# Two-layer relative-position attention with a gated four-expert MLP, eight images

A Trainium2 kernel in raw Bass, and a series of changes to it. Each change is traced through the code, then its result is given.

The kernel takes eight images through two attention layers of six heads, processed as three head pairs, and a gated MLP of four experts. Each engine runs its own instruction stream: the Tensor engine fills two slots of `psT` and two banks of `psS`, the Scalar engine does exponentials, logarithms, `Gelu` and copies, the Vector engine does maxima, norms and sums, Pool does some elementwise steps, and the sync queue moves data through DRAM scratch. The list `MIX` interleaves the expert work of one image with the preparation of the next. Semaphores order everything: `INCS` lists the increments each stage makes, and `upto` turns an iteration, a stage and a local count into the absolute value that a wait needs.

## The inputs

The reference program's inputs, by name, type and shape:

~~~text
x: float32 [8, 32, 32, 96]
L0_conv_qkv_w: float32 [96, 288]
L0_conv_qkv_b: float32 [288]
L0_conv_proj_w: float32 [96, 96]
L0_conv_proj_b: float32 [96]
L0_conv_rel_pos_h: float32 [63, 16]
L0_conv_rel_pos_w: float32 [63, 16]
L1_attn_w_attn: float32 [96, 288]
L1_attn_w_proj: float32 [96, 96]
L1_ffn_gate_w: float32 [96, 4]
L1_ffn_gate_b: float32 [4]
L1_ffn_w1: float32 [4, 96, 384]
L1_ffn_b1: float32 [4, 384]
L1_ffn_w2: float32 [4, 384, 96]
L1_ffn_b2: float32 [4, 96]
~~~

## The kernel

This version passes the check below. Parts that the changes do not touch are left out, as marked.

~~~python
from contextlib import ExitStack
import concourse.bass as bass
from concourse import mybir
F32 = mybir.dt.float32
F32R = mybir.dt.float32r
BF16 = mybir.dt.bfloat16
ALU = mybir.AluOpType
ACT = mybir.ActivationFunctionType
AX = mybir.AxisListType.X
B, HS, WS, C = 8, 32, 32, 96
T = HS * WS
NH, HD = 6, 16
P = 128
NT = T // P
HALF = 512
NC = T // HALF
PAIRS = NH // 2
NE, HID = 4, 384
HJ = HID // P
GROUP = C // 32
SCALE = HD ** -0.5
BIG = 1.0e30
WIN = 2 * HS - 1
GN_EPS, LN_EPS, GATE_EPS = 1e-5, 1e-5, 1e-9
REL_STEP = 4
REL_FILLS = HS // REL_STEP
ATT_FILLS = NH * NT
Q_SLOTS = (0, 0, 1, 1, 0, 2)
K_SLOTS = (0, 1, 0, 1, 2, 0)
C_ID, C_GRP, C_TIE, C_S1, C_S2, C_END = 0, 128, 224, 240, 241, 242
STAGES = ("p_gn", "p_qkv0", "gn", "attn1", "p_rel", "lead", "turn", "attn0", "qkv0", "attn0b", "norm", "mix")
LEAD = 8
def max_cols(layer, t, kc):
    return max(0, min(HALF, (t + 1) * P - kc * HALF)) if layer else HALF
def max_steps(layer, heads):
    return [(h, t, kc) for h in heads for t in range(NT) for kc in range(NC) if max_cols(layer, t, kc)]
MAX_STEPS = {"attn0": max_steps(0, range(2, NH)), "attn1": max_steps(1, range(2, NH)), "lead": max_steps(0, range(2))}
PER_PAIR = [len(MAX_STEPS[s]) // (PAIRS - 1) for s in ("attn0", "attn1")]
LEAD_EARLY = 8
MAXES = [("max", i) for i in range(2 * NT)]
MIX = ([("val0", 0), ("val0", 1)] + [("rel", g) for g in range(6)]
       + [("ln", 0), ("gate", 0), ("up", 0), ("up", 1), ("den", 0), ("down", 0), ("up", 2), ("rel", 6), ("down", 1), ("res", 0),
          ("up", 3), ("down", 2), ("rel", 7), ("up", 4), ("down", 3), ("nrm", 0), ("back", 0), ("up", 5), ("down", 4),
          ("up", 6), ("tr", 0), ("down", 5), ("up", 7), ("qk", 0), ("qk", 1), ("down", 6), ("val", 0), ("lev", 0), ("val", 1),
          ("back", 1), ("up", 8), ("down", 7), ("up", 9), ("down", 8), ("up", 10), ("back", 2), ("down", 9)]
       + MAXES[:2] + [("up", 11)] + MAXES[2:4] + [("down", 10)] + MAXES[4:6] + [("down", 11)] + MAXES[6:8] + [("back", 3)]
       + MAXES[8:])
def there(stage, kind):
    if stage in ("p_gn", "p_qkv0", "p_rel"):
        return kind == "first"
    if stage in ("gn", "qkv0", "rel"):
        return kind in ("first", "second", "body")
    if stage in ("attn1", "turn", "norm", "a"):
        return kind != "first"
    return kind != "last"
def parts(kind):
    return [p for p in ("rel", "a", "next_mix") if there(p, kind)]
def part_of(what):
    return "a" if what[0] in ("up", "down", "back", "gate") else "rel" if what[0] in ("rel", "val0") else "next_mix"
def steps(stage, kind):
    return [x for x in MIX if part_of(x) in parts(kind)]
def fills(stage, kind):
    return [x for x in steps(stage, kind) if x[0] in ("up", "rel", "max", "res", "tr", "qk", "val", "val0")]
def by_act(what):
    return what[0] in ("up", "tr", "val", "val0")
_ATT = {"attn0": 1, "attn1": 1}
_PROJ = {"norm": 1, "next_mix": 1}
_DEN = {"turn": 1, "next_mix": 1}
_GN = {"p_gn": 1, "gn": 1}
_QKV0 = {"p_qkv0": 1, "qkv0": 1}
_LEVELS = {"p_qkv0": 2, "qkv0": 2, "next_mix": 2}
_NORMS = {**_GN, **_PROJ}
INCS = {
    "xt_in": {"gn": 16}, "x0_in": {"attn0": 16}, "out_done": {"a": 16},
    "gstat": _GN, "xnt_gn": _GN,
    "var_ready": _NORMS, "ln_var": _NORMS, "rs0": _NORMS,
    "t_full": {"p_qkv0": 4, "attn1": ATT_FILLS, "p_rel": REL_FILLS, "attn0": 2 * NT, "qkv0": 2,
               "attn0b": ATT_FILLS - 2 * NT, "rel": REL_FILLS + 2, "a": NE * HJ, "next_mix": 6 + 2 * NT},
    "s_full": {**{s: len(m) for s, m in MAX_STEPS.items()}, "norm": 4, "a": 2 * NE},
    "m_full": {"attn1": PAIRS, "lead": 1, "attn0": PAIRS - 1, "a": 1},
    "gsum_full": _GN, "gsum_free": _GN,
    "y_full": {"a": NE},
    "o_free": {s: PAIRS for s in _ATT},
    "lvl1": _LEVELS, "lvl2": _LEVELS, "lvl3": {"p_qkv0": 2, "qkv0": 2, "next_mix": 1},
    "lvl3_k1": {"next_mix": 1}, "wide3": {"p_qkv0": 2, "qkv0": 2},
    "spill_q": {"p_qkv0": 32, "qkv0": 32, "next_mix": 16}, "spill_k": {"p_qkv0": 32, "qkv0": 32, "next_mix": 16},
    "qr_in": {"p_qkv0": 96, "qkv0": 96}, "ab_in": {"p_qkv0": 384, "qkv0": 384},
    "l1_in": {"next_mix": 192}, "l1_first": {"next_mix": 192},
    "rel_lead": {"p_rel": 2 * REL_FILLS, "rel": 2 * REL_FILLS},
    "rowmax": {"attn1": PAIRS - 1, "lead": 1, "attn0": PAIRS - 1},
    "negmax_in": {"attn1": 16 * PAIRS, "lead": 16, "attn0": 16 * (PAIRS - 1)},
# ... lines 92 to 96 left out
    "pool_chain": {"turn": 4},
    "dve_chain": {"p_gn": 8, "gn": 8, "norm": 8, "a": 12, "next_mix": 10},
}
for _r in "tsmy":
    INCS[f"{_r}_free"] = dict(INCS[f"{_r}_full"])
INCS["ta_free"] = {"p_qkv0": 2, "rel": 2, "a": NE * HJ, "next_mix": 3}
INCS["t_free"] |= {"p_qkv0": 2, "rel": REL_FILLS, "a": 0, "next_mix": 3 + 2 * NT}
START = 2
def kind_of(it):
    if it is None:
        return "first"
    return "body" if not isinstance(it, int) else {0: "second", B - 2: "pre"}.get(it, "last")
def incs(sem, stage, kind):
    table = INCS[sem]
    if stage == "mix":
        return sum(table.get(p, 0) for p in parts(kind))
    return table.get(stage, 0) if there(stage, kind) else 0
def before(sem, stage, kind):
    return sum(incs(sem, s, kind) for s in STAGES[:STAGES.index(stage)])
def total(sem, kind):
    return before(sem, "mix", kind) + incs(sem, "mix", kind)
PER = {s: total(s, "body") for s in INCS}
def upto(sem, it, stage, n):
    kind = kind_of(it)
    here = START + before(sem, stage, kind) + n
    if it is None:
        return here
    here += total(sem, "first")
    if kind == "second":
        return here
    if kind == "last":
        return here + total(sem, "second") + (B - 3) * PER[sem] + total(sem, "pre")
    return it * PER[sem] + (total(sem, "second") - PER[sem] + here)
def att_t(layer, n):
    return ("attn0b", n - 2 * NT) if layer == 0 and n >= 2 * NT else (f"attn{layer}", n)
def att_m(layer, p):
    return ("attn1", p) if layer else ("attn0", p - 1) if p else ("lead", 0)
def next_layer0(it):
    return kind_of(it) in ("first", "second", "body")
def next_lead(it):
    return kind_of(it) != "last"
def t_slot(stage, n):
    return n % 2
def s_bank(stage, n):
    return n % 2
def q_from(layer, kt):
    return kt * P if layer else 0
def build(nc, x_tok, x_t, consts, hots, masks, w_qkv0, b_qkv0, w_p0, b_p0, rel_h, rel_w, w_qkv1, w_p1, gate_w, gate_b,
          w1, b1, w2, b2, out):
    with ExitStack() as ctx:
        def sb(name, shape, dt=F32):
            return ctx.enter_context(nc.sbuf_tensor(name, shape, dt))
        def ps(name, shape):
            return ctx.enter_context(nc.psum_tensor(name, shape, F32))
        sems = {n: ctx.enter_context(nc.semaphore(n)) for n in INCS}
# ... lines 152 to 195 left out
        const_in = ctx.enter_context(nc.semaphore("const_in"))
        setup = ctx.enter_context(nc.semaphore("setup"))
        first_x = ctx.enter_context(nc.semaphore("first_x"))
# ... lines 199 to 258 left out
        scr = nc.dram_tensor("scr", [C, 2, 3, T], BF16).ap()
        scr32 = nc.dram_tensor("scr32", [C, 4, T], F32).ap()
        scr_d = scr.rearrange("(h d) s l t -> d s l h t", d=HD)
        scr1 = nc.dram_tensor("scr1", [C, 2, 3, T], BF16).ap()
# ... lines 263 to 281 left out
            def fill_slots(dst, src_d, s, slots, heads, done):
                for n, l in enumerate(slots):
                    sp.dma_start(dst[n * HD:(n + 1) * HD, heads, :], src_d[:, s, l, heads]).then_inc(done, 16)
            def gather(it, layer, p):
                sp.wait_ge(o_free, upto("o_free", it, f"attn{layer}", p + 1))
                for hh in range(2):
                    for c in range(NC):
                        h, j = 2 * p + hh, 32 * (2 * hh + c)
                        rows, cols = slice(h * HD, (h + 1) * HD), slice(c * HALF, (c + 1) * HALF)
                        sp.dma_start(au[rows, cols], ot[j:j + HD, p, :]).then_inc(au_in, 16)
                        sp.dma_start(lb[rows, cols], ot[j + HD:j + 2 * HD, p, :]).then_inc(au_in, 16)
# ... lines 293 to 301 left out
            def spill_k0(it, st):
                sp.wait_ge(wide3, upto("wide3", it, st, 2))
                sp.dma_start(scr32[:, 2:4], qb_raw[0:C, 2:4, :]).then_inc(spill_k, 16)
                sp.wait_ge(spill_k, upto("spill_k", it, st, 32))
            def operands0(heads):
                fill_slots(qa, scr_d, 0, Q_SLOTS[:4], heads, ab_in)
                fill_slots(ka, scr_d, 1, K_SLOTS[:4], heads, ab_in)
                for n in range(2):
                    rows = slice(64 + n * HD, 64 + (n + 1) * HD)
                    sp.dma_start(qb_raw[rows, heads, :], scr32_d[:, n, heads]).then_inc(ab_in, 16)
                    sp.dma_start(kb_raw[rows, heads, :], scr32_d[:, 3 - n, heads]).then_inc(ab_in, 16)
# ... lines 313 to 323 left out
            def load_x(row):
                sp.dma_start(xg[0:C, :], x_t[row]).then_inc(xt_in, 16)
            def attention1(it):
                if next_layer0(it):
                    load_x(it + 2)
                for p in range(PAIRS):
                    gather(it, 1, p)
# ... lines 331 to 344 left out
            def store(it, row):
                sp.wait_ge(y_free, upto("y_free", it, "mix", NE))
                sp.dma_start(out[row], x2[:, :, :]).then_inc(out_done, 16)
# ... lines 348 to 371 left out
        def _(pe):
            mm = nc.tensor.matmul
            def take_t(it, stage, n):
                pe.wait_ge(t_free, upto("t_free", it, stage, n - 1))
                return psT[:, t_slot(stage, n), :]
            def take_mixed(it, stage, what):
                all_fills = fills(stage, kind_of(it))
                n = all_fills.index(what)
                until = all_fills[:n - 1] if n >= 2 else []
                act = len([x for x in until if by_act(x)])
                if until and by_act(until[-1]):
                    pe.wait_ge(ta_free, upto("ta_free", it, stage, act))
                else:
                    pe.wait_ge(t_free, upto("t_free", it, stage, len(until) - act))
                return psT[:, t_slot(stage, n), :]
            def qk(layer, o, s):
                k, w, x = C + 1 - layer, wqkv[layer], (xg, xnt)[layer]
                for c in range(NC):
                    last = mm(o[0:C, c * HALF:(c + 1) * HALF], w[0:k, s * C:(s + 1) * C],
                              x[0:k, c * HALF:(c + 1) * HALF], start=True, stop=True)
                last.then_inc(t_full, 1)
            def val(layer, o, half):
                k, w, x = C + 1 - layer, wqkv[layer], (xg, xnt)[layer]
                for i in range(4):
                    t = 4 * half + i
                    last = mm(o[:, i * C:(i + 1) * C], x[0:k, t * P:(t + 1) * P], w[0:k, 2 * C:3 * C],
                              start=True, stop=True)
                last.then_inc(t_full, 1)
# ... lines 400 to 409 left out
            def max_scores(it, st, fill):
                h, t, kc = MAX_STEPS[st][fill]
                layer = 1 if st == "attn1" else 0
                n = max_cols(layer, t, kc)
                pe.wait_ge(s_free, upto("s_free", it, st, fill - 1))
                bank = psS[:, s_bank(st, fill), :]
                q, k, rows = ((qa, ka, P), (qr, kr, C))[layer]
# ... lines 417 to 422 left out
            def transpose_max(it, layer, p):
                ms, n = att_m(layer, p)
                if layer == 1 and p == 0:
                    pe.wait_ge(t_free, upto("t_free", it, ms, 0))
                else:
                    pe.wait_ge(rowmax, upto("rowmax", it, ms, p if layer else n + 1))
                pe.wait_ge(m_free, upto("m_free", it, ms, n))
                mm(psM[0:2 * NT, 0:P], mrow[:, p % 2, :], ident, is_transpose=True, start=True,
                   stop=True).then_inc(m_full, 1)
            def attention(it, layer):
# ... lines 433 to 471 left out
                for p in range(PAIRS):
# ... lines 473 to 479 left out
                    if next_q:
                        next_qkv(it, "qkv0", n)
                    if layer == 0:
                        pe.wait_ge(negmax_in, upto("negmax_in", it, st, 16 * p))
                    else:
                        pe.wait_ge(negmax_in, upto("negmax_in", it, st, 16 * (p + 1)))
                    for kt in range(NT):
                        for hh in range(2):
                            scores(p, kt, hh)
                            if hh == 1 and kt >= 1:
                                values(p, kt - 1)
                            for stage, fill in ahead[cut[2 * kt + hh]:cut[2 * kt + hh + 1]]:
                                if stage == "lead" and fill == 0:
                                    pe.wait_ge(ab_in, upto("ab_in", it, "lead", 0))
                                max_scores(it, stage, fill)
                        if kt == 1 and layer == 1 and p == 1 and next_layer0(it):
                            group_means(it, "gn")
                        if kt == NT - 2 and p + 1 < PAIRS:
                            transpose_max(it, layer, p + 1)
                        elif kt == NT - 2 and lead:
                            transpose_max(it, 0, 0)
                        if layer == 0 and p == PAIRS - 1 and it is not None:
                            if kt == 1:
                                res_norm(it)
# ... lines 504 to 506 left out
            def res_norm(it):
                pe.wait_ge(att_ready, upto("att_ready", it, "turn", 1))
                for b in range(NC):
                    pe.wait_ge(s_free, upto("s_free", it, "norm", b - 1))
                    for i in range(4):
                        t = 4 * b + i
                        last = mm(psS[:, b, i * C:(i + 1) * C], att[0:C, t * P:(t + 1) * P], wp[1][:, :], start=True,
                                  stop=True)
                    last.then_inc(s_full, 1)
            def tr_norm(it):
                pe.wait_ge(xn_tok_ready, upto("xn_tok_ready", it, "norm", 1))
                for b in range(NC):
                    pe.wait_ge(s_free, upto("s_free", it, "norm", b + 1))
                    for i in range(4):
                        last = mm(psS[0:C, b, i * P:(i + 1) * P], xn_tok[:, 4 * b + i, :], ident, is_transpose=True,
                                  start=True, stop=True)
                    last.then_inc(s_full, 1)
            def res(it, stage, layer):
                k = C + 1 - layer
                pe.wait_ge(att_ready, upto("att_ready", it, stage, 1))
                o = take_mixed(it, stage, ("res", layer))
                for t in range(NT):
                    a = (t // 4) * HALF + (t % 4) * C
                    last = mm(o[:, a:a + C], att[0:k, t * P:(t + 1) * P], wp[layer][0:k, :], start=True, stop=True)
                last.then_inc(t_full, 1)
            def tr(it, stage, layer):
                pe.wait_ge(xn_tok_ready, upto("xn_tok_ready", it, stage, 1))
                o = take_mixed(it, stage, ("tr", layer))
                for t in range(NT):
                    last = mm(o[0:C, t * P:(t + 1) * P], xn_tok[:, t, :], ident, is_transpose=True, start=True,
                              stop=True)
                last.then_inc(t_full, 1)
            def gate_scores(it):
                pe.wait_ge(s_free, upto("s_free", it, "mix", 0))
                pe.wait_ge(m_free, upto("m_free", it, "mix", 0))
                for t in range(NT):
                    last = mm(psM[:, t * NE:(t + 1) * NE], xf[:, t * P:(t + 1) * P], gw[:, :], start=True, stop=True)
                last.then_inc(m_full, 1)
            def up(it, stage, n):
                o, (x, j) = take_mixed(it, stage, ("up", n)), divmod(n, HJ)
                a = x * HID + j * P
                for c in range(NC):
                    last = mm(o[:, c * HALF:(c + 1) * HALF], w1s[:, a:a + P], xf[:, c * HALF:(c + 1) * HALF],
                              start=True, stop=True)
                last.then_inc(t_full, 1)
            def down(it, stage, n):
                x, j = divmod(n, HJ)
                if j == 0:
                    pe.wait_ge(s_free, upto("s_free", it, stage, 2 * x))
                fs = fills(stage, kind_of(it))
                written = len([f for f in fs[:fs.index(("up", n)) + 1] if by_act(f)])
                pe.wait_ge(ta_free, upto("ta_free", it, stage, written))
                for c in range(NC):
                    last = mm(psS[0:C, c, :], w2s[:, n, :], hbuf[:, n % 4, c * HALF:(c + 1) * HALF], start=j == 0,
                              stop=j == HJ - 1)
                    if j == HJ - 1:
                        last.then_inc(s_full, 1)
                    elif c == NC - 1:
                        last.then_inc(h_used, 1)
            def back(it, stage, x):
                i = x
                pe.wait_ge(s_free, upto("s_free", it, stage, 2 * i + 2))
                pe.wait_ge(y_free, upto("y_free", it, stage, i))
                if i == 0:
                    pe.wait_ge(m_free, upto("m_free", it, stage, 1))
                    pe.wait_ge(o_free, upto("o_free", it, stage, 0))
                for t in range(NT):
# ... lines 574 to 576 left out
            def first_maxima(it, stage, i):
                o, (h, t) = take_mixed(it, stage, ("max", i)), divmod(i, NT)
                q, k, rows, layer = qr, kr, C, 1
                for c in range(NC):
                    n = max_cols(layer, t, c)
                    if not n:
                        continue
                    diagonal = layer == 1 and n < HALF or (t + 1) * P == (c + 1) * HALF and layer == 1
                    last = mm(o[:, c * HALF:c * HALF + n], q[0:rows, h, t * P:(t + 1) * P],
                              k[0:rows, h, c * HALF:c * HALF + n], start=True, stop=not diagonal)
                    if diagonal:
                        last = mm(o[:, c * HALF + n - P:c * HALF + n], ident_b[:, :], mask_q[:, :], start=False,
                                  stop=True)
                last.then_inc(t_full, 1)
            def mix(it):
                for what, n in steps("mix", kind_of(it)):
                    if what == "gate":
                        gate_scores(it)
                    elif what == "val0":
                        val(0, take_mixed(it, "mix", (what, n)), n)
                    elif what == "rel":
                        if n == 0:
                            pe.wait_ge(qr_in, upto("qr_in", it, "mix", 0))
                        bias(take_mixed(it, "mix", (what, n)), n)
                    elif what == "up":
                        up(it, "mix", n)
                    elif what == "down":
                        down(it, "mix", n)
                    elif what == "back":
                        back(it, "mix", n)
                    elif what == "res":
                        res(it, "mix", n)
                    elif what == "tr":
                        tr(it, "mix", n)
                    elif what == "qk":
                        if n == 0:
                            fs = fills("mix", kind_of(it))
                            written = len([f for f in fs[:fs.index(("tr", 0)) + 1] if by_act(f)])
                            pe.wait_ge(ta_free, upto("ta_free", it, "mix", written))
                        qk(1, take_mixed(it, "mix", ("qk", n)), n)
# ... lines 617 to 622 left out
            def group_means(it, st):
                pe.wait_ge(gstat, upto("gstat", it, st, 1))
                mm(psM[0:C, 256:258], group, gst[:, :], start=True, stop=True).then_inc(gsum_full, 1)
            def next_qkv(it, st, first=None):
                def maxima(a, b):
                    for fill in range(first + a, first + b) if first is not None else ():
                        max_scores(it, "attn0", fill)
                pe.wait_ge(xnt_gn, upto("xnt_gn", it, "gn" if st == "qkv0" else "p_gn", 1))
                qk(0, take_t(it, st, 0), 0)
                maxima(0, 2)
# ... lines 633 to 669 left out
        def rel_views(dst, base, g, o):
            o = o.rearrange("p (i r) -> p i r", r=256)[:, :, 0:NH * HS]
            r = slice(REL_STEP * g, REL_STEP * (g + 1))
            return ((dst[base:base + HS].rearrange("p h (a b) -> p a h b", b=WS)[:, r],
                     o[0:HS].rearrange("p i (h b) -> p i h b", h=NH)),
                    (dst[base + HS:base + 2 * HS].rearrange("p h (a b) -> p h a b", b=WS)[:, :, :, r],
                     o[HS:2 * HS].rearrange("p i (h a) -> p h a i", h=NH)))
        @block.scalar
        def _(act):
            A = nc.scalar.activation
            def rstd_guess(it, stage, v, lnv, y):
                act.wait_ge(var_ready, upto("var_ready", it, stage, 1))
                A(lnv, v, ACT.Ln).then_inc(ln_var, 1)
                act.wait_ge(ln_var, upto("ln_var", it, stage, 1))
                A(y, lnv, ACT.Exp, scale=-0.5).then_inc(rs0, 1)
            def exp_table():
                nc.scalar.preload_act_table_set("natural_log_exp_and_others")
            def levels_a(it, stage, layer, s):
                n = s if layer == 0 else fills(stage, kind_of(it)).index(("qk", s))
                if s == 0:
                    act.wait_ge(spill_q, upto("spill_q", it, stage, 0))
                    act.wait_ge(spill_k, upto("spill_k", it, stage, 0))
                act.wait_ge(t_full, upto("t_full", it, stage, n + 1))
                A(split[:, s, 0, :], psT[0:C, t_slot(stage, n), :], ACT.Copy, scale=(1.0, SCALE)[s]).then_inc(lvl1, 1)
            def keep_values(it, stage, layer, b):
                n = 2 + b if stage == "p_qkv0" else fills(stage, kind_of(it)).index(("val" if layer else "val0", b))
                act.wait_ge(t_full, upto("t_full", it, stage, n + 1))
                A(vs[layer][:, 4 * b:4 * b + 4, :, 0:HD],
                  psT[:, t_slot(stage, n), 0:4 * C].rearrange("p (t h d) -> p t h d", t=4, h=NH),
                  ACT.Copy).then_inc(ta_free, 1)
            def levels_b(it, stage, layer, s):
                freed = s + 1
                if layer == 1:
                    fs = fills(stage, kind_of(it))
                    freed = len([f for f in fs[:fs.index(("qk", s)) + 1] if not by_act(f)])
                act.wait_ge(t_free, upto("t_free", it, stage, freed))
                A(split[:, s, 1, :], res_of[s][0:C, :], ACT.Copy).then_inc(lvl2, 1)
            def levels_c(it, stage, s):
                act.wait_ge(lvl1, upto("lvl1", it, stage, s + 1))
                A(wide[:, 2 * s, :], split[:, s, 0, :], ACT.Copy)
                act.wait_ge(lvl3, upto("lvl3", it, stage, s + 1))
                A(wide[:, 2 * s + 1, :], split[:, s, 2, :], ACT.Copy).then_inc(wide3, 1)
            def neg_max(it, layer, p):
                ms, n = att_m(layer, p)
                act.wait_ge(m_full, upto("m_full", it, ms, n + 1))
                act.wait_ge(negmax_in, upto("negmax_in", it, ms, 16 * max(p - 1, 0) if layer else 0))
                A(negm[layer][:, p % 2, :], psM[0:2 * NT, 0:P], ACT.Copy, scale=-1.0).then_inc(m_free, 1)
                act.wait_ge(m_free, upto("m_free", it, ms, n + 1))
                row = (qb_raw, qr)[layer][C:C + 1, 2 * p:2 * p + 2, :]
                act.dma_start(row.rearrange("o h (t q) -> o (h t) q", q=P),
                              negm_raw[layer][:, p % 2, :]).then_inc(negmax_in, 16)
            def attention(it, layer):
                st = f"attn{layer}"
                def evacuate(p):
                    if layer == 0 and p == 0 and it is not None:
                        act.wait_ge(att_ready, upto("att_ready", it, "attn0", 0))
                    act.wait_ge(p_used, upto("p_used", it, st, 2 * NT * (p + 1)))
                    act.wait_ge(au_in, upto("au_in", it, st, 0))
                    A(ot[:, p, :], psO, ACT.Copy).then_inc(o_free, 1)
                if layer == 1:
                    neg_max(it, 1, 0)
                    exp_table()
                for p in range(PAIRS):
                    next_q = layer == 0 and next_layer0(it)
                    if next_q and p == 1:
                        for s in range(2):
                            levels_a(it, "qkv0", 0, s)
                    for kt in range(NT):
                        for hh in range(2):
                            n = (p * NT + kt) * 2 + hh
                            ts, m = att_t(layer, n)
                            act.wait_ge(t_full, upto("t_full", it, ts, m + 1))
                            act.wait_ge(p_used, upto("p_used", it, st, max(n - 3, 0)))
                            q0 = q_from(layer, kt)
                            A(probs[:, n % 4, q0:T], psT[:, t_slot(ts, m), q0:T], ACT.Exp).then_inc(t_free, 1)
                        if kt == 0 and p >= 1:
                            evacuate(p - 1)
                        if kt == NT - 2 and p + 1 < PAIRS:
                            neg_max(it, layer, p + 1)
                        elif kt == NT - 2 and layer == 1 and next_lead(it):
                            neg_max(it, 0, 0)
                        if kt == 1 and p == 1 and layer == 1 and next_layer0(it):
                            rstd_guess(it, "gn", gm[:, 3:4], gm[:, 4:5], gm[:, 5:6])
                        if kt == 2 and p == 0 and layer == 0 and it is not None:
                            den(it, "turn")
                        if layer == 0 and p == PAIRS - 1 and it is not None and kt == 2:
                            rstd_guess(it, "norm", sm[:, 5, :], sm[:, 6, :], sm[:, 7, :])
                        if next_q and p == 1 and kt in (0, 1):
                            levels_b(it, "qkv0", 0, kt)
                        if next_q and p == 1 and kt == 3:
                            levels_c(it, "qkv0", 0)
                        if next_q and p == 2 and kt == 1:
                            levels_c(it, "qkv0", 1)
                evacuate(PAIRS - 1)
            def den(it, stage):
                act.wait_ge(au_in, upto("au_in", it, stage, 0))
                act.wait_ge(lvl3, upto("lvl3", it, stage, 0))
                A(il[:, :], lb[:, :], ACT.Ln).then_inc(lnl, 1)
                act.wait_ge(lnl, upto("lnl", it, stage, 1))
                A(il[:, :], il[:, :], ACT.Exp, scale=-1.0).then_inc(il0, 1)
            def rel(it, stage, g, fill):
                if g == 0:
                    act.wait_ge(spill_q, upto("spill_q", it, stage, 0))
                    act.wait_ge(spill_k, upto("spill_k", it, stage, 0))
                act.wait_ge(t_full, upto("t_full", it, stage, fill + 1))
                rows, cols = rel_views(qa, 64, g, psT[:, t_slot(stage, fill), :])
                A(rows[0], rows[1], ACT.Copy).then_inc(rel_lead, 1)
                A(cols[0], cols[1], ACT.Copy).then_inc(rel_lead, 1)
            def tr(it, stage, layer):
                n = fills(stage, kind_of(it)).index(("tr", layer))
                act.wait_ge(t_full, upto("t_full", it, stage, n + 1))
                A(xnt[0:C, :], psT[0:C, t_slot(stage, n), :], ACT.Copy).then_inc(ta_free, 1)
            def gelu(it, stage, n):
                fill = fills(stage, kind_of(it)).index(("up", n))
                used = n - 4
                done = used // HJ
                if done >= 0 and used % HJ == HJ - 1:
                    act.wait_ge(s_full, upto("s_full", it, stage, 2 * (done + 1)))
                elif done >= 0:
                    act.wait_ge(h_used, upto("h_used", it, stage, (HJ - 1) * done + used % HJ + 1))
                act.wait_ge(t_full, upto("t_full", it, stage, fill + 1))
                A(hbuf[:, n % 4, :], psT[:, t_slot(stage, fill), :], ACT.Gelu).then_inc(ta_free, 1)
            def expert_out(it, stage, x):
                i = x
                act.wait_ge(y_full, upto("y_full", it, stage, i))
                for c in range(NC):
                    act.wait_ge(s_full, upto("s_full", it, stage, 2 * i + c + 1))
                    A(yt[:, c * HALF:(c + 1) * HALF], psS[0:C, c, :], ACT.Identity,
                      bias=b2s[:, x:x + 1]).then_inc(s_free, 1)
            def mix(it):
                for what, n in steps("mix", kind_of(it)):
                    if what == "gate":
                        act.wait_ge(gate_max_ready, upto("gate_max_ready", it, "mix", 1))
                        A(g4[:, 1], g4[:, 0], ACT.Exp).then_inc(gate_exp_ready, 1)
                    elif what == "val0":
                        keep_values(it, "mix", 0, n)
                    elif what == "rel":
                        rel(it, "mix", n, fills("mix", kind_of(it)).index((what, n)))
                    elif what == "up":
                        gelu(it, "mix", n)
                    elif what == "down" and n % HJ == HJ - 1:
                        expert_out(it, "mix", n // HJ)
                    elif what == "ln":
                        den(it, "mix")
                    elif what == "nrm":
                        exp_table()
                        rstd_guess(it, "mix", sm[:, 5, :], sm[:, 6, :], sm[:, 7, :])
                    elif what == "tr":
                        tr(it, "mix", n)
                    elif what == "qk":
                        levels_a(it, "mix", 1, n)
                    elif what == "val":
                        keep_values(it, "mix", 1, n)
                    elif what == "lev":
                        for s in range(2):
                            levels_b(it, "mix", 1, s)
            act.wait_ge(const_in, 16 * len(loads))
            act.wait_ge(setup, n_setup)
            exp_table()
            rstd_guess(None, "p_gn", gm[:, 3:4], gm[:, 4:5], gm[:, 5:6])
            for s in range(2):
                levels_a(None, "p_qkv0", 0, s)
            for b in range(2):
                keep_values(None, "p_qkv0", 0, b)
            for s in range(2):
                levels_b(None, "p_qkv0", 0, s)
            for s in range(2):
                levels_c(None, "p_qkv0", s)
            for g in range(REL_FILLS):
                rel(None, "p_rel", g, g)
            rstd_guess(None, "gn", gm[:, 3:4], gm[:, 4:5], gm[:, 5:6])
            neg_max(None, 0, 0)
# ... lines 842 to 853 left out
            attention(B - 1, 1)
            den(B - 1, "turn")
            rstd_guess(B - 1, "norm", sm[:, 5, :], sm[:, 6, :], sm[:, 7, :])
            mix(B - 1)
        @block.gpsimd
        def _(pool):
            def level3(it, stage):
                for s in range(1 if stage == "mix" else 2):
                    pool.wait_ge(lvl2, upto("lvl2", it, stage, s + 1))
                    nc.gpsimd.tensor_tensor(split[:, s, 2, :], res_of[s][0:C, :], split[:, s, 1, :],
                                            ALU.subtract).then_inc(lvl3, 1)
            def den(it):
                g = nc.gpsimd
                pool.wait_ge(il0, upto("il0", it, "turn", 1))
                g.tensor_tensor(lb[:, :], lb[:, :], il[:, :], ALU.mult).then_inc(pool_chain, 1)
                pool.wait_ge(pool_chain, upto("pool_chain", it, "turn", 1))
                g.tensor_tensor(lb[:, :], lb[:, :], il[:, :], ALU.mult).then_inc(pool_chain, 1)
                g.tensor_tensor(att[0:C, :], il[:, :], il[:, :], ALU.add).then_inc(pool_chain, 1)
                pool.wait_ge(pool_chain, upto("pool_chain", it, "turn", 3))
                g.tensor_tensor(il[:, :], att[0:C, :], lb[:, :], ALU.subtract).then_inc(pool_chain, 1)
                pool.wait_ge(pool_chain, upto("pool_chain", it, "turn", 4))
                g.tensor_tensor(att[0:C, :], il[:, :], au[:, :], ALU.mult).then_inc(att_ready, 1)
            level3(None, "p_qkv0")
            level3(None, "qkv0")
            level3(None, "mix")
            den(0)
            level3(0, "qkv0")
            level3(0, "mix")
            with pool.Fori(1, B - 2) as it:
# ... lines 883 to 889 left out
        def _(dve):
            V = nc.vector
            done = [0]
            def ready(ins):
                done[0] += 1
                ins.then_inc(setup, 1)
                dve.wait_ge(setup, done[0])
# ... lines 897 to 920 left out
            def link(it, stage, ins):
                key = (kind_of(it), stage)
                count[key] = count.get(key, 0) + 1
                ins.then_inc(dve_chain, 1)
                dve.wait_ge(dve_chain, upto("dve_chain", it, stage, count[key]))
            def newton(it, stage, v, y, tmp, out):
                dve.wait_ge(rs0, upto("rs0", it, stage, 1))
                link(it, stage, V.tensor_tensor(tmp, y, y, ALU.mult))
                link(it, stage, V.tensor_tensor(tmp, tmp, v, ALU.mult))
                link(it, stage, V.tensor_scalar(tmp, tmp, -0.5, 1.5, ALU.mult, ALU.add))
                link(it, stage, V.tensor_tensor(out, y, tmp, ALU.mult))
# ... lines 932 to 965 left out
            def maxima(it, st, fills):
                layer = 1 if st == "attn1" else 0
                for fill in fills:
# ... lines 969 to 971 left out
                    V.reduce_max(mx[layer][:, p % 2, (h % 2) * NT + t, kc:kc + 1],
                                 psS[:, s_bank(st, fill), 0:max_cols(layer, t, kc)], AX).then_inc(s_free, 1)
                    if (fill + 1) % PER_PAIR[layer] == 0:
                        dve.wait_ge(s_free, upto("s_free", it, st, fill + 1))
                        dve.wait_ge(m_full, upto("m_full", it, st, max(p - 1, 0)))
                        V.tensor_tensor(mrow[:, p % 2, :], mx[layer][:, p % 2, :, 0], mx[layer][:, p % 2, :, 1],
                                        ALU.max).then_inc(rowmax, 1)
            def den(it, st):
                dve.wait_ge(il0, upto("il0", it, st, 1))
                link(it, st, V.tensor_tensor(lb[:, :], lb[:, :], il[:, :], ALU.mult))
                link(it, st, V.scalar_tensor_tensor(out=il[:, :], in0=lb[:, :], scalar=2.0, in1=il[:, :],
                                                op0=ALU.subtract, op1=ALU.mult))
                V.scalar_tensor_tensor(out=att[0:C, :], in0=il[:, :], scalar=-1.0, in1=au[:, :], op0=ALU.mult,
                                       op1=ALU.mult).then_inc(att_ready, 1)
            def res(it, st, layer):
                old, new = ((x0, x1), (x1, x2))[layer]
                new_b, old_b = (x[:, :, :].rearrange("p (b t) c -> p b (t c)", b=NC) for x in (new, old))
# ... lines 989 to 996 left out
                else:
                    dve.wait_ge(out_done, upto("out_done", it, st, 0))
                    for b in range(NC):
                        dve.wait_ge(s_full, upto("s_full", it, st, b + 1))
                        V.tensor_tensor(new_b[:, b], psS[:, b, 0:4 * C], old_b[:, b], ALU.add).then_inc(s_free, 1)
                    dve.wait_ge(s_free, upto("s_free", it, st, 2))
                for t in range(NT):
                    ins = V.bn_stats(st6[:, t, :], new[:, t, :])
# ... lines 1005 to 1014 left out
                V.tensor_scalar(sm[:, 5, :], sm[:, 4, :], LN_EPS, None, ALU.add).then_inc(var_ready, 1)
            def nrm(it, st, layer):
                new = (x1, x2)[layer]
                newton(it, st, sm[:, 5, :], sm[:, 7, :], sm[:, 9, :], sm[:, 10, :])
                for t in range(NT):
                    ins = V.tensor_scalar(xn_tok[:, t, :], new[:, t, :], sm[:, 8, t:t + 1], sm[:, 10, t:t + 1],
                                          ALU.subtract, ALU.mult)
                ins.then_inc(xn_tok_ready, 1)
# ... lines 1023 to 1026 left out
                def over(row):
                    return row.unsqueeze(2).to_broadcast([P, NT, NE])
# ... lines 1029 to 1049 left out
            def first_maxima(it, st, n):
                fill = fills(st, kind_of(it)).index(("max", n))
                cols = (n % NT + 1) * P
                if n == 0:
                    dve.wait_ge(m_full, upto("m_full", it, st, 0))
                dve.wait_ge(t_full, upto("t_full", it, st, fill + 1))
                V.reduce_max(mrow[:, 0, n:n + 1], psT[:, t_slot(st, fill), 0:cols], AX).then_inc(t_free, 1)
# ... lines 1057 to 1065 left out
            def norm(it):
                res(it, "norm", 1)
                nrm(it, "norm", 1)
                for b in range(NC):
                    dve.wait_ge(s_full, upto("s_full", it, "norm", 2 + b + 1))
                    V.tensor_copy(xf[0:C, b * HALF:(b + 1) * HALF], psS[0:C, b, :]).then_inc(s_free, 1)
            def rel(it, stage, g, fill):
                o = psT[:, t_slot(stage, fill), :]
                views = zip(rel_views(qa, 64, g, o), rel_views(qb, 0, g, o))
                for i, (lead, rest) in enumerate(views):
                    dve.wait_ge(rel_lead, upto("rel_lead", it, stage, 2 * g + i + 1))
                    ins = V.tensor_tensor(rest[0], rest[1], lead[0], ALU.subtract)
                ins.then_inc(t_free, 1)
# ... lines 1079 to 1164 left out
def _hots(np):
    key = np.arange(T)
    return np.concatenate([key[None, :] // WS == np.arange(HS)[:, None],
                           key[None, :] % WS == np.arange(WS)[:, None]]).astype(np.float32)
def _masks(np):
    i, j = np.arange(P)[:, None], np.arange(P)[None, :]
    return np.concatenate([np.where(j > i, -BIG, 0), np.where(i > j, -BIG, 0)], 1).astype(np.float32)
def kernel(x, L0_conv_qkv_w, L0_conv_qkv_b, L0_conv_proj_w, L0_conv_proj_b, L0_conv_rel_pos_h, L0_conv_rel_pos_w,
# ... lines 1173 to 1176 left out
    def table(r):
        return np.tile(np.asarray(r)[::-1].T, (len(K_SLOTS), 1))
# ... lines 1179 to 1193 left out
    args = [nc.dram_tensor(n, a.shape, mybir.dt.from_np(a.dtype), kind="ExternalInput").ap()
            for n, a in arrays.items()]
    out = nc.dram_tensor("out", (B, P, NT, C), F32, kind="ExternalOutput").ap()
# ... lines 1197 to 1201 left out
~~~

## The check

Each version is built for the chip and then run in the instruction-level simulator with its race detector on. The run must end, and the outputs must be finite and agree with the reference within bounds. A version can fail by a data race (a PSUM bank conflict among them), a semaphore race, a deadlock, NaN or inf, wrong values, a read of memory that it has not written, or a refusal by the build. The simulator fills memory that was never written with NaN and refuses most reads of bytes that still belong to an earlier tile.

## Change 1, to the kernel above

~~~diff
--- before.py
+++ after.py
@@ -734,6 +734,8 @@
                     if next_q and p == 1:
                         for s in range(2):
                             levels_a(it, "qkv0", 0, s)
+                        for b in range(2):
+                            keep_values(it, "qkv0", 0, b)
                     for kt in range(NT):
                         for hh in range(2):
                             n = (p * NT + kt) * 2 + hh
~~~

Inside layer 0's attention, at pair 1, the change has the Scalar engine call `keep_values(it, "qkv0", 0, b)` for both halves, right after the two `levels_a` calls. Two things are to be checked: whether the `psT` slots read there hold value projections and `vs[0]` is no longer needed by `values`, and whether every `ta_free` increment made in stage `qkv0` is counted in `INCS`.

Because the stage is not `"p_qkv0"`, `keep_values` takes its fill from `fills(stage, kind_of(it)).index(...)`. `MIX` begins with the two `val0` steps, so n is 0 and 1. In stage `qkv0`, fill 0 is written by `qk(0, take_t(it, st, 0), 0)`, so slot 0 holds a query projection.

That slot has another reader. `levels_a` increments only `lvl1`. The `t_free` that `levels_b` awaits comes from the engine that forms the remainder in `res_of[s]` after `split[:, s, 0, :]`; Pool cannot read PSUM, so this is the Vector engine. `keep_values` waits for `t_full` alone, already met. It reads columns 0 to 383 of slot 0, one 2 KiB bank, unordered with the Vector read. The Trainium skill's page "PSUM — Partial Sum Buffer" states that two such reads in one quadrant collide.

The same instruction's write to `vs[0]`, while pairs 1 and 2 still call `values`, is a second fault; its operand read comes first. `INCS["ta_free"]` has no `qkv0` entry, but the printed waits on `ta_free` come later, in `mix`.

Verdict: it fails with a data race.

Result: the version failed with a data race.

~~~text
PsumBankConflict: PSUM bank conflict (core 0): Activation READ(psT) and the earlier DVE READ(psT) both use PSUM bank 0, partitions 0-31, and nothing orders them: the earlier instruction is DVE instruction #149 and engine Activation is only synchronized with DVE instructions through #146. Two engines may not access one 2048-byte PSUM bank within the same 32-partition quadrant at the same time, reads included and whether or not their bytes overlap (here partitions 0-95 on DVE and 0-127 on Activation): the bank is one single-ported RAM per partition and the hardware does not arbitrate. On trn2 the NEFF runs to completion and NRT reports TRAINIUM_NC_ERROR_TYPE_PSUM_COLLISION (NRT_EXEC_COMPLETED_WITH_ERR, code 1004), a colliding read can return corrupted data and a colliding Activation or DVE write is mostly dropped; measured for every pairing of a PE write, an Activation read or write and a DVE read or write in one block, clean across quadrants and across banks. Order the two with a semaphore wait, or put them on different banks. (neuron-cc's scheduler fences such pairs, in a pass concourse does not run; Tile serializes the accesses to each PSUM bank.)
[cut]
~~~

## Change 2, to the kernel above

~~~diff
--- before.py
+++ after.py
@@ -38,13 +38,13 @@
 PER_PAIR = [len(MAX_STEPS[s]) // (PAIRS - 1) for s in ("attn0", "attn1")]
 LEAD_EARLY = 8
 MAXES = [("max", i) for i in range(2 * NT)]
-MIX = ([("val0", 0), ("val0", 1)] + [("rel", g) for g in range(6)]
-       + [("ln", 0), ("gate", 0), ("up", 0), ("up", 1), ("den", 0), ("down", 0), ("up", 2), ("rel", 6), ("down", 1), ("res", 0),
-          ("up", 3), ("down", 2), ("rel", 7), ("up", 4), ("down", 3), ("nrm", 0), ("back", 0), ("up", 5), ("down", 4),
-          ("up", 6), ("tr", 0), ("down", 5), ("up", 7), ("qk", 0), ("qk", 1), ("down", 6), ("val", 0), ("lev", 0), ("val", 1),
-          ("back", 1), ("up", 8), ("down", 7), ("up", 9), ("down", 8), ("up", 10), ("back", 2), ("down", 9)]
-       + MAXES[:2] + [("up", 11)] + MAXES[2:4] + [("down", 10)] + MAXES[4:6] + [("down", 11)] + MAXES[6:8] + [("back", 3)]
-       + MAXES[8:])
+MIX = ([("val0", 0), ("val0", 1), ("rel", 0), ("up", 0), ("rel", 1), ("up", 1), ("rel", 2), ("down", 0), ("rel", 3), ("ln", 0),
+        ("up", 2), ("rel", 4), ("down", 1), ("den", 0), ("rel", 5), ("up", 3), ("res", 0), ("down", 2), ("rel", 6), ("up", 4),
+        ("nrm", 0), ("down", 3), ("rel", 7), ("tr", 0), ("up", 5), ("qk", 0), ("qk", 1), ("val", 0), ("lev", 0), ("val", 1),
+        ("up", 6), ("gate", 0), ("down", 4), ("up", 7), ("back", 0), ("down", 5), ("up", 8), ("down", 6), ("up", 9), ("down", 7),
+        ("back", 1)]
+       + MAXES[:2] + [("down", 8)] + MAXES[2:4] + [("up", 10)] + MAXES[4:6] + [("down", 9), ("back", 2)] + MAXES[6:8]
+       + [("up", 11)] + MAXES[8:10] + [("down", 10)] + MAXES[10:12] + [("down", 11), ("back", 3)] + MAXES[12:])
 def there(stage, kind):
     if stage in ("p_gn", "p_qkv0", "p_rel"):
         return kind == "first"
@@ -543,6 +543,8 @@
                     last = mm(psM[:, t * NE:(t + 1) * NE], xf[:, t * P:(t + 1) * P], gw[:, :], start=True, stop=True)
                 last.then_inc(m_full, 1)
             def up(it, stage, n):
+                if n == 0:
+                    pe.wait_ge(s_free, upto("s_free", it, stage, 0))
                 o, (x, j) = take_mixed(it, stage, ("up", n)), divmod(n, HJ)
                 a = x * HID + j * P
                 for c in range(NC):
~~~

The change reorders `MIX`, interleaving `rel` with `up` and `down` and moving `gate` behind `val`, and adds a wait on `s_free` before the first `up`. Two things are to be checked: whether `xf` is fully written before `up` reads it ahead of `gate_scores`, and whether the new order lets every engine's waits in `gate`, `expert_out`, `back` and `take_mixed` be met without a cycle.

`norm` on the Vector engine fills `xf` with two `V.tensor_copy` instructions, each with `.then_inc(s_free, 1)`. They are the last two of the four `s_free` counts of stage `norm`. `upto("s_free", it, "mix", 0)` sums all stages before `mix`, and the counts of `mix` come from `expert_out`, which itself needs `down`. That value is reached only when both copies are finished. `up` 0 now waits for it, and the later matmuls stand behind it on the Tensor queue.

`HJ` is 3, so `expert_out` runs at `down` 2, 5, 8 and 11. The last three need 1, 2 and 3 counts of `y_full`; `back` 0, 1 and 2 stand before those steps. Each `back` x follows `down` 3x + 2, and `gate` precedes `back` 0, which needs its `m_free`. Each `up` n precedes `down` n and, from n = 4, follows `down` n - 4, which frees its `hbuf` slot.

`take_mixed` waits for the fill two places earlier. `ln`, `den`, `res`, `nrm`, `tr` and `qk` keep their order. Each of these waits points to an earlier step or its own, so no circle closes.

Verdict: it passes the check.

Result: the version passed the check.

## Change 3, to the kernel above

~~~diff
--- before.py
+++ after.py
@@ -750,7 +750,7 @@
                             neg_max(it, 0, 0)
                         if kt == 1 and p == 1 and layer == 1 and next_layer0(it):
                             rstd_guess(it, "gn", gm[:, 3:4], gm[:, 4:5], gm[:, 5:6])
-                        if kt == 2 and p == 0 and layer == 0 and it is not None:
+                        if kt == 3 and p == 0 and layer == 0 and it is not None:
                             den(it, "turn")
                         if layer == 0 and p == PAIRS - 1 and it is not None and kt == 2:
                             rstd_guess(it, "norm", sm[:, 5, :], sm[:, 6, :], sm[:, 7, :])
~~~

The change moves the Scalar engine's `den(it, "turn")` in layer 0's attention from `kt == 2` to `kt == 3` of pair 0. Two things are to be checked: whether `att_ready` can still reach the value that `evacuate(0)` awaits without a cycle of waits, and whether `lb`, `il` and `au` stay untouched by other writers from the later `den` until its consumers finish.

`evacuate(0)` is called at pair 1 with `kt == 0` and waits for `upto("att_ready", it, "attn0", 0)`, which includes the one count of stage `turn`. `den(it, "turn")` is now issued at pair 0 with `kt == 3`. `NT` is 8, so four more `kt` steps of pair 0 separate it from that wait on the Scalar queue. Pool's `den` waits only for `il0` and its own `pool_chain` before it increments `att_ready`. On the Tensor engine the printed waits on `att_ready` are in `res_norm`, called at pair 2, and in `res`, in `mix`. The two extra exponentials now ahead of `den`, with n of 6 and 7, wait for `t_full` and `p_used`. No circle closes.

`gather(it, 0, p)` rewrites `au` and `lb`, but first waits for `o_free` of `attn0`, whose first count comes from `evacuate(0)`. That stands behind `att_ready`, set by Pool's last read of `il` and `au`. The layer-1 gathers are finished before `den` reads `lb`, through its `au_in` wait. `il` is next written by the Vector engine's `residual(it, "qkv0", 0, 1)`, which waits for `att_ready`, or, where `next_layer0(it)` is false, by `den(it, "mix")`, which waits for the `attn0` gathers. The buffers stay stable across the later `den`.

Verdict: it passes the check.

Result: the version passed the check.
